# A change to a kernel

A Trainium2 kernel in raw Bass. Each change is traced through the code before it is run; then its result is given, and at the end why.

## The inputs

The reference program's inputs, by name, type and shape:

~~~text
x: float32 [8, 256, 512]
cond_2048: float32 [8, 512]
L0_cond_W_emb: float32 [512, 1024]
L0_cond_b_emb: float32 [1024]
L0_cond_g_norm: float32 [512]
L0_cond_W_qkv: float32 [512, 1536]
L0_cond_g_q: float32 [32]
L0_cond_g_k: float32 [32]
L0_cond_W_out: float32 [512, 512]
L1_cond_Wq: float32 [16, 256, 16]
L1_cond_Wk: float32 [16, 256, 16]
L1_cond_Wv: float32 [16, 256, 16]
L1_cond_Wo: float32 [256, 256]
~~~

## The kernel

This version passes the check below. Parts that the changes do not touch are left out, as marked.

~~~python
import concourse.bass as bass
from concourse import mybir
from contextlib import ExitStack
B, N, D, H, HD = 8, 256, 512, 16, 32
P = 128
NT = N // P
KC = D // P
G = 4
NG = H // G
NP = H // 2
S1, DK = 512, 16
ET, QT = N // P, S1 // P
SHIFT_ROW = 3 * HD
PAIR = 7 * HD
# ... lines 15 to 34 stand in the diff
ALU = mybir.AluOpType
AX = mybir.AxisListType
def at(batch, per_batch, more):
    return batch * per_batch + more
def wait(eng, sem, value):
    if not isinstance(value, int) or value > 0:
        eng.wait_ge(sem, value)
def settle(eng, count, batch):
    if not isinstance(batch, int):
        eng.sem_inc(count, 1)
def f32(ap):
    return ap.bitcast(F32)
def build(nc, x, cond, W_emb, b_emb, g_norm, W_qkv, g_q, g_k, W_out, L1_Wq, L1_Wk, L1_Wv, L1_Wo, out):
    ctx = ExitStack()
    with ctx:
        def sb(name, shape, dt=F32, where=ctx):
            return where.enter_context(nc.sbuf_tensor(name, shape, dt))
        def sem(name):
            return ctx.enter_context(nc.semaphore(name))
        wqkv_hi = sb("wqkv_hi", [P, KC, 3 * D], F32R)
        wqkv_lo = sb("wqkv_lo", [P, KC, 3 * D], F32R)
        wout_hi = sb("wout_hi", [P, KC, D], F32R)
        wout_lo = sb("wout_lo", [P, KC, D], F32R)
# ... lines 58 to 73 left out
        w_out_in = sb("w_out_in", [P, KC, D], F32, staging)
        w_emb_in = sb("w_emb_in", [P, KC, 2 * D], F32, staging)
        w_qkv_in = sb("w_qkv_in", [P, KC, 3 * D], F32, staging)
        rows_in = sb("rows_in", [12, P], F32, staging)
        cond_in = sb("cond_in", [B, D], F32, staging)
        staging.close()
        qk_split = sb("qk_split", [P, 2, NT, H, 3 * HD], F32R)
        q_stack = sb("q_stack", [SHIFT_ROW + 1, H, N], F32R)
        k_stack = sb("k_stack", [SHIFT_ROW + 1, H, N], F32R)
        qk_raw = sb("qk_raw", [P, NT, 2, D])
# ... lines 84 to 90 stand in the diff
        head_t = sb("head_t", [P, H])
        x_in = sb("x_in", [P, NT, D])
        x_ms = sb("x_ms", [P, NT])
# ... lines 94 to 99 stand in the diff
        maxima = sb("maxima", [P, 2, NT, H // 2])
        shift_T = [sb(f"shift_T{k}", [H, P], F32R) for k in range(2)]
        o_n = [sb(f"o_n{k}", [P, N]) for k in range(2)]
        ident_zero = o_n[0][:, 0:P]
        x1 = sb("x1", [P, NT, D])
# ... lines 105 to 121 left out
        ps_a, ps_b, ps_c = bank("ps_a"), bank("ps_b"), bank("ps_c")
        s_cond, s_rows, s_wemb, s_wout, s_wo1, s_w1, s_gains = map(
            sem, ["s_cond", "s_rows", "s_wemb", "s_wout", "s_wo1", "s_w1", "s_gains"])
        s_wqkv = [sem(f"s_wqkv{k}") for k in range(KC)]
        s_x, s_resid, s_mask, s_out = map(sem, ["s_x", "s_resid", "s_mask", "s_out"])
        s_shift = [sem(f"s_shift{k}") for k in range(2)]
        s_const, s_ident, s_condT, s_condT_sb, s_mod_ps, s_mod_b, s_mod, s_wsplit, s_w1sb, s_wo1sb, s_gain = map(
            sem, ["s_const", "s_ident", "s_condT", "s_condT_sb", "s_mod_ps", "s_mod_b", "s_mod", "s_wsplit",
                  "s_w1sb", "s_wo1sb", "s_gain"])
        s_whi, s_ones, s_wdiag = sem("s_whi"), sem("s_ones"), sem("s_wdiag")
        p_xT, p_qkv, p_stack, p_max, p_maxT, p_logit, p_o, p_wout = map(
# ... lines 133 to 140 stand in the diff
        v_xn, v_x, v_ms, v_nt, v_y, v_qkn, v_stack, v_max, v_shift, v_oy, v_o, v_x1 = map(
            sem, ["v_xn", "v_x", "v_ms", "v_nt", "v_y", "v_qkn", "v_stack", "v_max", "v_shift", "v_oy", "v_o",
                  "v_x1"])
        v_q1, v_k1, v_v1, v_score1, v_e1lo, v_head1, v_x2 = map(
# ... lines 145 to 150 stand in the diff
        block = ctx.enter_context(nc.Block())
        def steps(eng, step):
            step(None, None, None, None, 0)
            step(None, None, None, 0, 1)
# ... lines 155 to 226 left out
        def _(pool):
# ... lines 228 to 238 left out
            def copy(dst, src):
                return g.tensor_scalar(dst, src, 1.0, 0.0, ALU.mult, ALU.add)
# ... lines 241 to 256 left out
            def modulation(n):
                wait(pool, a_xnT, at(n, 4, 0))
                settle(pool, passed_pool, n)
                pool.wait_ge(s_mod, 2)
                g.tensor_copy(mod_cur[:], mod_all[:, n]).then_inc(g_mod, 1)
            def x_split(n):
                pool.wait_ge(a_xnT, at(n, 4, 4))
                settle(pool, passed_pool, n)
                if not isinstance(n, int) or n > 0:
                    pool.wait_ge(p_qkv, at(n, 6, 0))
                    settle(pool, passed_pool, n)
# ... lines 268 to 275 stand in the diff
            def split(f, j):
                t, k = j // 2, j % 2
                dst = qk_split[:, k, t]
                val = qk_raw[:, t, k].rearrange("p (h d) -> p h d", d=HD)
                lo, again = (1, 2) if k == 0 else (2, 1)
                pool.wait_ge(a_hi, at(f, 4, j + 1))
                g.tensor_tensor(dst[:, :, lo * HD:(lo + 1) * HD], val, f32(dst[:, :, 0:HD]),
                                ALU.subtract).then_inc(g_split, 1)
                copy(dst[:, :, again * HD:(again + 1) * HD], f32(dst[:, :, 0:HD])).then_inc(g_split, 1)
            def o_lo_part(b, grp):
                pool.wait_ge(a_ohi, at(b, NG, grp + 1))
                g.tensor_tensor(o_lo[:, grp], o_n[grp % 2][:], f32(o_hi[:, grp]), ALU.subtract).then_inc(g_olo, 1)
            def mask_bias(l):
                pool.wait_ge(s_mask, at(l, 16, 16))
                settle(pool, passed_pool, l)
                wait(pool, v_score1, at(l, 4, 0))
                settle(pool, passed_pool, l)
                g.tensor_scalar(pad_bias[:], mask_bc[:], -1.0, 1.0, ALU.mult, ALU.add).then_inc(g_pad0, 1)
                pool.wait_ge(g_pad0, at(l, 1, 1))
                settle(pool, passed_pool, l)
                g.tensor_scalar(pad_bias[:], pad_bias[:], NEG, 0.0, ALU.mult, ALU.add).then_inc(g_pad, 1)
            def k1_split(l):
                pool.wait_ge(v_k1, at(l, 1, 1))
                settle(pool, passed_pool, l)
                copy(k1, kv1[0:96]).then_inc(g_k1hi, 1)
# ... lines 301 to 303 left out
            def step(r, l, b, f, n):
                if f is not None and isinstance(f, int) and f == 0:
                    gains()
                    layer1_weights()
# ... lines 308 to 313 stand in the diff
                        k_gain(f, s // 2)
                    if f is not None and s in HI_SLOTS:
# ... lines 316 to 329 stand in the diff
            a = nc.scalar
            a.preload_act_table_set("natural_log_exp_and_others")
            act.wait_ge(s_const, 7)
            def weights_hi():
                for c in range(KC):
                    act.wait_ge(s_wqkv[c], 16)
                    a.activation(wqkv_hi[:, c], w_qkv_in[:, c], ACT.Copy).then_inc(s_whi, 1)
            def wout_hi_part():
                act.wait_ge(s_wdiag, KC)
                a.activation(wout_hi[:], w_out_in[:], ACT.Copy).then_inc(s_whi, 1)
# ... lines 340 to 346 stand in the diff
                act.wait_ge(a_xms, at(n, 2, 2))
                wait(act, v_x, at(n, 2, 0))
                a.activation(x_y[:], x_ms[:], ACT.Ln, bias=eps_col[:]).then_inc(a_xln, 1)
                act.wait_ge(a_xln, at(n, 1, 1))
                a.activation(x_y[:], x_y[:], ACT.Exp, scale=-0.5).then_inc(a_xy, 1)
            def modulate(n, j):
# ... lines 353 to 368 stand in the diff
                a.activation(head_y[:, j], head_ms[:, j], ACT.Ln, bias=eps_col[:]).then_inc(a_ln, 1)
                act.wait_ge(a_ln, at(f, 4, j + 1))
                a.activation(head_y[:, j], head_y[:, j], ACT.Exp, scale=-0.5).then_inc(a_y, 1)
            def qk_hi(f, j):
                t, k = j // 2, j % 2
                act.wait_ge(v_qkn, at(f, 4, j + 1))
                wait(act, p_stack, at(f, 4 * NG, 0))
                a.activation(qk_split[:, k, t, :, 0:HD], qk_raw[:, t, k].rearrange("p (h d) -> p h d", d=HD),
# ... lines 377 to 391 stand in the diff
                act.wait_ge(p_stack, at(f, 4 * NG, j + 1))
                a.activation(dst[0:SHIFT_ROW, grp * G:(grp + 1) * G, t * P:(t + 1) * P],
                             ps[0:SHIFT_ROW, :].rearrange("p (h n) -> p h n", h=G), ACT.Copy).then_inc(a_stack, 1)
            def exp(b, h):
                act.wait_ge(p_logit, at(b, H, h + 1))
                wait(act, p_o, at(b, H, h - 1) if h >= 2 else at(b, H, 0))
                a.activation(e[h % 2][:].rearrange("p t n -> p (t n)"), ps_logit[h % 2][:],
                             ACT.Exp).then_inc(a_e, 1)
            def o_reciprocal(b, pair):
                grp, k = pair // 2, pair % 2
                act.wait_ge(p_o, at(b, H, 2 * pair + 2))
                wait(act, g_olo, at(b, NG, grp - 1) if grp >= 2 else at(b, NG, 0))
                o = o_n[grp % 2][k * 2 * HD:(k + 1) * 2 * HD, :]
                a.activation(o, ps_o[pair % 2][2 * HD:4 * HD, 0:N], ACT.Ln).then_inc(a_oln, 1)
                act.wait_ge(a_oln, at(b, NP, pair + 1))
                a.activation(o, o, ACT.Exp, scale=-1.0).then_inc(a_oy, 1)
            def o_hi_part(b, grp):
                act.wait_ge(v_o, at(b, NP, 2 * grp + 2))
                wait(act, p_wout, at(b, 2, 0))
                a.activation(o_hi[:, grp], o_n[grp % 2][:], ACT.Copy).then_inc(a_ohi, 1)
# ... lines 412 to 426 left out
            def e1_hi_out(l, q):
                act.wait_ge(p_eT, at(l, 4, q + 1))
                wait(act, p_o1, at(l, 4, q))
                a.activation(e1_hi[:].rearrange("p t n -> p (t n)"), ps_b[:], ACT.Copy).then_inc(a_e1hi, 1)
            def sums1_out(l, q):
                act.wait_ge(p_o1, at(l, 4, q + 1))
                if q == 0:
                    act.wait_ge(g_k1lo, at(l, 1, 1))
                a.activation(sums1[:, q * P:(q + 1) * P], ps_c[0:4 * DK, 0:P], ACT.Copy).then_inc(a_sums, 1)
            def step(r, l, b, f, n):
                if n is not None and isinstance(n, int) and n == 0:
                    x_squares(n, 0)
                    x_squares(n, 1)
                    x_rsqrt(n)
                    weights_hi()
                if f is not None and isinstance(f, int) and f == 0:
                    wout_hi_part()
                for s in range(H):
                    if b is not None:
# ... lines 446 to 481 stand in the diff
                        if s == 9:
                            x_rsqrt(n)
                    if n is not None and s in XT_SLOTS:
                        modulate(n, XT_SLOTS[s])
                    if b is not None and s % 2 == 0 and s >= 2:
                        o_reciprocal(b, s // 2 - 1)
            steps(act, step)
        @block.vector
        def _(dve):
            v = nc.vector
            dve.wait_ge(s_condT, 1)
            v.tensor_copy(cond_T[:].rearrange("p b c -> p c b"),
                          ps_a[:, 0:KC * B].rearrange("p (c b) -> p c b", b=B)).then_inc(s_condT_sb, 1)
            v.tensor_copy(biasgain_T[:], ps_a[:, 64:76]).then_inc(s_condT_sb, 1)
            def all_modulations():
                dve.wait_ge(s_condT_sb, 2)
                dve.wait_ge(s_mod_ps, 1)
                v.tensor_tensor(mod_all[:].rearrange("p b c -> p c b"),
                                ps_b[:, 0:2 * KC * B].rearrange("p (c b) -> p c b", b=B),
                                biasgain_T[:, 0:8].unsqueeze(2).to_broadcast([P, 8, B]), ALU.add).then_inc(s_mod_b, 1)
# ... lines 502 to 520 left out
            def newton(y, ms, t, count, seen):
                v.tensor_tensor(t, y, y, ALU.mult).then_inc(count, 1)
                dve.wait_ge(count, seen(1))
                v.scalar_tensor_tensor(out=t, in0=ms, scalar=EPS, in1=t, op0=ALU.add, op1=ALU.mult).then_inc(count, 1)
                dve.wait_ge(count, seen(2))
                v.tensor_scalar(t, t, -0.5, 1.5, ALU.mult, ALU.add).then_inc(count, 1)
                dve.wait_ge(count, seen(3))
                return v.tensor_tensor(y, y, t, ALU.mult)
            def x_normalise(n):
                dve.wait_ge(a_xy, at(n, 1, 1))
                newton(x_y[:], x_ms[:], x_t[:], v_xn, lambda k: at(n, 4, k)).then_inc(v_xn, 1)
                dve.wait_ge(v_xn, at(n, 4, 4))
                for t in range(NT):
# ... lines 534 to 540 stand in the diff
                dve.wait_ge(a_y, at(f, 4, j + 1))
                newton(head_y[:, j], head_ms[:, j], head_t[:], v_nt, lambda m: at(f, 12, 3 * j + m)).then_inc(v_y, 1)
                dve.wait_ge(v_y, at(f, 4, j + 1))
                dve.wait_ge(a_raw, at(f, 4, j + 1))
                if k == 1:
                    dve.wait_ge(g_kgain, at(f, 2, t + 1))
                val = qk_raw[:, t, k].rearrange("p (h d) -> p h d", d=HD)
                v.tensor_tensor(val, val, head_y[:, j].unsqueeze(2).to_broadcast([P, H, HD]),
                                ALU.mult).then_inc(v_qkn, 1)
            def stack_out(f, j, ps):
                grp, k, t = j // 4, j // 2 % 2, j % 2
                dst = (q_stack, k_stack)[k]
                dve.wait_ge(p_stack, at(f, 4 * NG, j + 1))
                v.tensor_copy(dst[0:SHIFT_ROW, grp * G:(grp + 1) * G, t * P:(t + 1) * P],
                              ps[0:SHIFT_ROW, :].rearrange("p (h n) -> p h n", h=G)).then_inc(v_stack, 1)
            def row_max(b, h):
                dve.wait_ge(p_max, at(b, H, h + 1))
                v.tensor_reduce(maxima[:, h // 8, :, h % 8], ps_max[:].rearrange("p (t n) -> p t n", t=NT),
                                AX.X, ALU.max).then_inc(v_max, 1)
# ... lines 560 to 566 stand in the diff
                ps = ps_o[pair % 2]
                o = o_n[grp % 2][k * 2 * HD:(k + 1) * 2 * HD, :]
                sums, dens = ps[0:2 * HD, 0:N], ps[2 * HD:4 * HD, 0:N]
                v.scalar_tensor_tensor(out=dens, in0=dens, scalar=-1.0, in1=o, op0=ALU.mult,
                                       op1=ALU.mult).then_inc(v_oy, 1)
                v.tensor_tensor(o, sums, o, ALU.mult).then_inc(v_oy, 1)
                dve.wait_ge(v_oy, at(b, 2 * NP, 2 * pair + 2))
                v.scalar_tensor_tensor(out=o, in0=dens, scalar=2.0, in1=o, op0=ALU.add,
                                       op1=ALU.mult).then_inc(v_o, 1)
# ... lines 576 to 582 stand in the diff
                v.scalar_tensor_tensor(out=q1[32:64], in0=ps_c[32:64, :], scalar=-(DK ** -0.5),
                                       in1=f32(q1[32:64]), op0=ALU.mult, op1=ALU.subtract).then_inc(v_q1, 1)
            def k1_mask(l):
                dve.wait_ge(p_proj1, at(l, 2, 2))
                dve.wait_ge(s_mask, at(l, 16, 16))
                wait(dve, v_head1, at(l, 3, 0))
                v.tensor_tensor(kv1[0:96], ps_c[0:96, :], mask_bc[0:96, :], ALU.mult).then_inc(v_k1, 1)
            def v1_lo(l):
                dve.wait_ge(a_v1, at(l, 1, 1))
                v.tensor_tensor(v1[:, :, DK:2 * DK], ps_c[:, 0:QT * DK].rearrange("p (t d) -> p t d", d=DK),
                                f32(v1[:, :, 0:DK]), ALU.subtract).then_inc(v_v1, 1)
            def score1(l, q):
                dve.wait_ge(p_score1, at(l, 4, q + 1))
                dve.wait_ge(g_pad, at(l, 1, 1))
                wait(dve, p_eT, at(l, 4, q - 1) if q >= 2 else at(l, 4, 0))
                settle(dve, passed_dve, l)
                v.tensor_tensor_reduce(out=e1[q % 2][:], in0=ps_c[:], in1=pad_bias[:], scale=1.0, scalar=3e38,
                                       op0=ALU.add, op1=ALU.min, accum_out=min1[:, q:q + 1]).then_inc(v_score1, 1)
# ... lines 601 to 604 left out
            def head1_out(r):
# ... lines 606 to 611 left out
                v.tensor_tensor(head1_T, head1_T, mask_bc[0:2 * DK], ALU.mult).then_inc(v_head1, 1)
            def x2_out(r, t):
                dve.wait_ge(p_out1, at(r, 2, t + 1))
                v.tensor_tensor(x1[:, t], (ps_b, ps_c)[t][:], x1[:, t], ALU.add).then_inc(v_x2, 1)
            def step(r, l, b, f, n):
# ... lines 617 to 620 left out
                if f is not None and isinstance(f, int) and f == 0:
                    more_weights()
                for s in range(H):
                    if b is not None and s in MAX3_SLOTS:
                        row_max(b, MAX3_SLOTS[s][0])
                    if f is not None and s in MAX_SLOTS:
                        row_max(f, MAX_SLOTS[s][0])
                    if f is not None and s in NORM_SLOTS:
# ... lines 629 to 656 stand in the diff
                        stack_out(f, STACK_SLOTS[s][1], ps_b)
                    if s == 4 and b is not None:
                        shift_out(b, 1)
                    if l is not None and s == 0:
                        o_norm(l, NP - 1)
                    if b is not None and s % 2 == 0 and s >= 2:
                        o_norm(b, s // 2 - 1)
                    if n is not None and s == 10 and not (isinstance(n, int) and n == 0):
                        x_normalise(n)
                    if s == 14 and f is not None:
                        shift_out(f, 0)
            steps(dve, step)
        @block.tensor
        def _(pe):
            mm, tr = nc.tensor.matmul, nc.tensor.transpose
# ... lines 672 to 674 left out
            for c in range(KC):
                tr(ps_a[:, c * B:(c + 1) * B], cond_in[:, c * P:(c + 1) * P], ident[0:B, 0:B])
            tr(ps_a[:, 64:76], rows_in[0:12, :], ident[0:12, 0:12]).then_inc(s_condT, 1)
            def modulation_product():
                pe.wait_ge(s_condT_sb, 2)
                pe.wait_ge(s_wemb, 16 * KC)
                for m in range(2 * KC):
                    for c in range(KC):
                        ins = mm(ps_b[:, m * B:(m + 1) * B], w_emb_in[:, c, m * P:(m + 1) * P], cond_T[:, :, c],
                                 start=(c == 0), stop=(c == KC - 1))
                ins.then_inc(s_mod_ps, 1)
            def product3(ps, a_hi_, a_lo_, w_hi_, w_lo_, toks, cols, part):
                todo = [(a, w, c) for c in range(KC) for a, w in ((a_hi_, w_hi_), (a_lo_, w_hi_), (a_hi_, w_lo_))]
                half = len(todo) // 2
                for n in range(part * half, (part + 1) * half):
                    a, w, c = todo[n]
                    ins = mm(ps[:], a[:, c, toks], w[:, c, cols], start=(n == 0), stop=(n == len(todo) - 1))
                return ins
            freed = {"a": (s_condT_sb, 2), "b": (s_mod_b, 1), "c": None}
            def use(name, reader, value):
                if freed[name] is not None:
                    wait(pe, *freed[name])
# ... lines 697 to 703 stand in the diff
                        ins = tr(ps[:, c * N + t * P:c * N + (t + 1) * P],
                                 x_in[:, t, (2 * j + c) * P:(2 * j + c + 1) * P], ident)
                ins.then_inc(p_xT, 1)
            def qkv_product(f, j, part):
# ... lines 708 to 714 stand in the diff
                if part == 1:
# ... lines 716 to 724 stand in the diff
                grp, k, t = j // 4, j // 2 % 2, j % 2
                name = ("ab" if grp < NG - 1 else "bc")[j % 2]
                ps = use(name, (a_stack, v_stack)[j % 2], at(f, 8, j // 2 + 1))
                pe.wait_ge(g_split, at(f, 8, 2 * (2 * t + k) + 2))
                for h in range(G):
                    ins = tr(ps[0:SHIFT_ROW, h * P:(h + 1) * P].bitcast(F32R), qk_split[:, k, t, grp * G + h, :],
                             ident_r[:])
                ins.then_inc(p_stack, 1)
            def max_logits(b, h):
                wait(pe, v_max, at(b, H, h))
                pe.wait_ge(a_stack, at(b, 8, 2 * (h // G + 1)))
                pe.wait_ge(v_stack, at(b, 8, 2 * (h // G + 1)))
                for t in range(NT):
                    ins = mm(ps_max[:, t * N:(t + 1) * N], q_stack[0:SHIFT_ROW, h, t * P:(t + 1) * P],
# ... lines 739 to 745 stand in the diff
                wait(pe, a_e, at(b, H, h - 1))
                pe.wait_ge(s_shift[h // 8], at(b, 32, 32))
                for t in range(NT):
                    ins = mm(ps_logit[h % 2][:, t * N:(t + 1) * N], k_stack[:, h, t * P:(t + 1) * P],
                             q_stack[:, h, :], start=True, stop=True)
                ins.then_inc(p_logit, 1)
            def weighted_v(b, h):
                pair, odd = h // 2, h % 2
# ... lines 754 to 760 stand in the diff
                             start=(odd == 0 and t == 0), stop=(odd == 1 and t == NT - 1))
                ins.then_inc(p_o, 1)
            def project1(l, k):
                w, m = ((wq1, 112), (wk1, 96))[k]
                ps = use("c", (v_q1, v_k1)[k], at(l, 1, 1))
                pe.wait_ge(v_x1, at(l, 2, 2))
                for t in range(ET):
                    ins = mm(ps[0:m, :], w[:, t, :], x1[:, t, :], start=(t == 0), stop=(t == ET - 1))
                ins.then_inc(p_proj1, 1)
            def v1_T(l):
                ps = use("c", v_v1, at(l, 1, 1))
                pe.wait_ge(a_vT, at(l, 1, 1))
                settle(pe, passed_pe, l)
                for t in range(QT):
                    ins = tr(ps[:, t * DK:(t + 1) * DK], kv1[96:112, t * P:(t + 1) * P], ident[96:112, 96:112])
                ins.then_inc(p_vT, 1)
            def scores1(l, q):
                ps = use("c", v_score1, at(l, 4, q + 1))
# ... lines 779 to 781 left out
            def e1_transposes(l, q):
                ps = use("b", v_e1lo, at(l, 4, q + 1))
                pe.wait_ge(a_e1, at(l, 4, q + 1))
                for t in range(QT):
                    ins = tr(ps[:, t * P:(t + 1) * P], e1[q % 2][:, t * P:(t + 1) * P], ident)
                ins.then_inc(p_eT, 1)
            def weighted_v1(l, q):
                ps = use("c", a_sums, at(l, 4, q + 1))
                pe.wait_ge(v_e1lo, at(l, 4, q + 1))
                pe.wait_ge(v_v1, at(l, 1, 1))
                for t in range(QT):
                    mm(ps[:, 0:P], v1[:, t, :], e1_hi[:, t, :], start=(t == 0), stop=False)
                    ins = mm(ps[:, 0:P], v1[:, t, :], e1_lo[:, t, :], start=False, stop=(t == QT - 1))
                ins.then_inc(p_o1, 1)
            def out1(r, t):
                ps = use("bc"[t], v_x2, at(r, 2, t + 1))
                pe.wait_ge(v_head1, at(r, 3, 3))
                mm(ps[:], wo1[:, t * P:(t + 1) * P], head1_T, start=True, stop=True).then_inc(p_out1, 1)
            def step(r, l, b, f, n):
# ... lines 801 to 810 stand in the diff
                    pe.wait_ge(s_ones, 2)
                if l is not None and isinstance(l, int) and l == 0:
                    pe.wait_ge(s_wsplit, KC + 1)
                    pe.wait_ge(s_w1sb, 7)
                    pe.wait_ge(s_wo1sb, 1)
                for s in range(H):
                    def products(part):
                        if f is not None and s in QKV_SLOTS:
                            qkv_product(f, QKV_SLOTS[s], part)
                        if l is not None and s in WOUT_SLOTS:
                            out_product(l, WOUT_SLOTS[s], part)
                    def stacks(k):
                        if b is not None and s in STACK3_SLOTS:
                            stack(b, STACK3_SLOTS[s][k])
# ... lines 825 to 859 stand in the diff
                        batch = f if half == 0 else b
                        if batch is not None:
                            max_T(batch, half)
                    if n is not None and s in XT_SLOTS:
                        x_T(n, XT_SLOTS[s])
# ... lines 865 to 867 left out
_OUT = ((B, N, D), 'float32')
# ... lines 869 to 884 left out
~~~

## The check

Each version is built for the chip and then run in the instruction-level simulator with its race detector on. The run must end, and the outputs must be finite and agree with the reference within bounds. A version can fail by a data race, a semaphore race, a deadlock, NaN or inf, wrong values, a read of memory that it has not written, or a refusal by the build. The simulator fills memory that was never written with NaN and refuses most reads of bytes that still belong to an earlier tile. The race detector takes semaphore waits and drains, with what follows from them, as order. Queue order serves between TensorE's matmuls and transposes, except in the row-tile case below; on another engine it does not order a compute instruction's write after an earlier compute instruction's read, whatever the distance. It also counts as data races, when nothing orders them, two engines on one PSUM bank and 32-partition quadrant, reads included; two matmuls from different row tiles of one tiling mode into one bank and quadrant; and two Pool instructions in which different Q7 cores both read or both write the same 16 partitions, the cores being counted from each operand's start partition. A wait on an engine's compute instruction covers its earlier compute instructions. Most reads of SBUF or PSUM bytes last written under another tensor's name are refused, padding included.

## Change 1, to the kernel above

~~~diff
--- before.py
+++ after.py
@@ -15,20 +15,22 @@
 ODD = 3 * HD
 EPS = 1e-6
 NEG = 1e30
-QKV_SLOTS = {0: 0, 1: 1, 2: 2, 3: 3, 6: 4, 7: 5}
-WOUT_SLOTS = {4: 0, 5: 1}
+QKV_SLOTS = {0: 0, 1: 1, 2: 2, 3: 3, 4: 4, 5: 5}
+STACK_SLOTS = {6: (0, 1), 7: (2, 3), 8: (4, 5), 9: (6, 7), 10: (8, 9), 11: (10, 11)}
 STACK3_SLOTS = {0: (12, 13), 1: (14, 15)}
-STACK_SLOTS = {8: (0, 1), 9: (2, 3), 10: (4, 5), 11: (6, 7), 12: (8, 9), 13: (10, 11)}
+MAX_SLOTS = {8: (0, 1), 9: (2, 3), 10: (4,), 11: (5, 6), 12: (7,), 13: (8, 9), 14: (10,), 15: (11,)}
 MAX3_SLOTS = {2: (12, 13), 3: (14, 15)}
-MAX_SLOTS = {10: (0, 1), 11: (2, 3), 12: (4, 5), 13: (6, 7), 14: (8, 9), 15: (10, 11)}
 MAX_T_SLOTS = {4: 1, 14: 0}
-XT_SLOTS = {11: 0, 12: 1}
-PROJ1_SLOTS = {6: 0, 7: 1}
-SCORE1_SLOTS = {8: 0, 9: 1, 10: 2, 11: 3}
-E1T_SLOTS = {10: 0, 11: 1, 12: 2, 13: 3}
-PV1_SLOTS = {11: 0, 12: 1, 13: 2, 14: 3}
+XT_SLOTS = {12: 0, 13: 1}
+WOUT_SLOTS = {6: 0, 7: 1}
+PROJ1_SLOTS = {8: 0, 9: 1}
+SCORE1_SLOTS = {10: 0, 11: 1, 12: 2, 13: 3}
+E1T_SLOTS = {12: 0, 13: 1, 14: 2, 15: 3}
+PV1_SLOTS = {13: 0, 14: 1, 15: 2}
 NORM_SLOTS = {1: 0, 2: 1, 3: 2, 4: 3}
 HI_SLOTS = {2: 0, 3: 1, 4: 2, 5: 3}
+O_SPLIT_SLOTS = {6: 0, 9: 1, 13: 2}
+PLACE_SLOT = 14
 F32 = mybir.dt.float32
 F32R = mybir.dt.float32r
 ACT = mybir.ActivationFunctionType
@@ -84,7 +86,6 @@
         o_hi = sb("o_hi", [P, NG, N], F32R)
         o_lo = sb("o_lo", [P, NG, N], F32R)
         v_raw = sb("v_raw", [P, NT, D])
-        squares = v_raw[:, 0]
         e = [sb(f"e{k}", [P, NT, N]) for k in range(2)]
         head_ms = sb("head_ms", [P, 4, H])
         head_y = sb("head_y", [P, 4, H])
@@ -94,6 +95,7 @@
         x_y = sb("x_y", [P, NT])
         x_t = sb("x_t", [P, NT])
         xn_T = sb("xn_T", [P, KC, N])
+        squares = [xn_T[:, 2 * k:2 * k + 2].rearrange("p c n -> p (c n)") for k in range(2)]
         xn_hi = sb("xn_hi", [P, KC, N], F32R)
         xn_lo = sb("xn_lo", [P, KC, N], F32R)
         v_pad = sb("v_pad", [P, NT, NP, PAIR])
@@ -133,8 +135,8 @@
             sem, ["p_xT", "p_qkv", "p_stack", "p_max", "p_maxT", "p_logit", "p_o", "p_wout"])
         p_proj1, p_vT, p_score1, p_eT, p_o1, p_out1 = map(
             sem, ["p_proj1", "p_vT", "p_score1", "p_eT", "p_o1", "p_out1"])
-        a_xms, a_xln, a_xy, a_xnT, a_raw, a_sq, a_ln, a_y, a_v, a_vpad, a_hi, a_stack, a_e, a_ohi = map(
-            sem, ["a_xms", "a_xln", "a_xy", "a_xnT", "a_raw", "a_sq", "a_ln", "a_y", "a_v", "a_vpad", "a_hi",
+        a_xms, a_xln, a_xy, a_xnT, a_raw, a_sq, a_ln, a_y, a_v, a_hi, a_stack, a_e, a_ohi = map(
+            sem, ["a_xms", "a_xln", "a_xy", "a_xnT", "a_raw", "a_sq", "a_ln", "a_y", "a_v", "a_hi",
                   "a_stack", "a_e", "a_ohi"])
         a_oln, a_oy = map(sem, ["a_oln", "a_oy"])
         a_q1, a_vT, a_v1, a_e1, a_e1hi, a_sums = map(sem, ["a_q1", "a_vT", "a_v1", "a_e1", "a_e1hi", "a_sums"])
@@ -145,6 +147,7 @@
             sem, ["v_q1", "v_k1", "v_v1", "v_score1", "v_e1lo", "v_head1", "v_x2"])
         g_mod, g_xhi, g_xlo, g_kgain, g_split, g_olo = map(
             sem, ["g_mod", "g_xhi", "g_xlo", "g_kgain", "g_split", "g_olo"])
+        g_vpad = sem("g_vpad")
         g_pad0, g_pad, g_k1hi, g_k1lo = map(sem, ["g_pad0", "g_pad", "g_k1hi", "g_k1lo"])
         passed_pool, passed_sp, passed_dve, passed_pe = map(
             sem, ["passed_pool", "passed_sp", "passed_dve", "passed_pe"])
@@ -268,8 +271,19 @@
                 copy(xn_hi[:], xn_T[:]).then_inc(g_xhi, 1)
                 pool.wait_ge(g_xhi, at(n, 1, 1))
                 g.tensor_tensor(xn_lo[:], xn_T[:], f32(xn_hi[:]), ALU.subtract).then_inc(g_xlo, 1)
+            def v_place(f, part):
+                pool.wait_ge(a_v, at(f, 2, 2))
+                settle(pool, passed_pool, f)
+                wait(pool, p_o, at(f, H, -4) if part == 0 else at(f, H, 0))
+                settle(pool, passed_pool, f)
+                pairs = slice(0, 6) if part == 0 else slice(6, NP)
+                for t in range(NT):
+                    src = v_raw[:, t].rearrange("p (m k d) -> p m k d", k=2, d=HD)
+                    for k in range(2):
+                        ins = copy(v_pad[:, t, pairs, 4 * k * HD:(4 * k + 1) * HD], src[:, pairs, k])
+                ins.then_inc(g_vpad, 1)
             def k_gain(f, t):
-                pool.wait_ge(a_raw, at(f, 4, 2 * t + 2))
+                pool.wait_ge(a_sq, at(f, 4, 2 * t + 2))
                 k = qk_raw[:, t, 1].rearrange("p (h d) -> p h d", d=HD)
                 gain = gain_bc[:].unsqueeze(1).to_broadcast([P, H, HD])
                 g.tensor_tensor(k, k, gain, ALU.mult).then_inc(g_kgain, 1)
@@ -308,6 +322,8 @@
                 if n is not None and isinstance(n, int) and n == 0:
                     modulation(n)
                 for s in range(H):
+                    if b is not None and s == 0:
+                        v_place(b, 1)
                     if l is not None and s == 1:
                         o_lo_part(l, NG - 1)
                     if f is not None and s in (1, 3):
@@ -316,14 +332,16 @@
                         split(f, HI_SLOTS[s])
                     if l is not None and s == 4:
                         mask_bias(l)
-                    if l is not None and s == 7:
+                    if l is not None and s == 9:
                         k1_split(l)
-                    if b is not None and s in (6, 9, 13):
-                        o_lo_part(b, s // 4 - 1)
+                    if b is not None and s in O_SPLIT_SLOTS:
+                        o_lo_part(b, O_SPLIT_SLOTS[s])
                     if n is not None and s == 9 and not (isinstance(n, int) and n == 0):
                         modulation(n)
-                    if n is not None and s == 13:
+                    if n is not None and s == 14:
                         x_split(n)
+                    if f is not None and s == PLACE_SLOT:
+                        v_place(f, 0)
             steps(pool, step)
         @block.scalar
         def _(act):
@@ -340,7 +358,7 @@
             def x_squares(n, t):
                 act.wait_ge(s_x, at(n, 16, 16))
                 wait(act, v_x, at(n, 2, 0))
-                wait(act, g_xlo, at(n, 1, 0))
+                wait(act, v_ms, at(n, 4, 0))
                 a.activation(xn_T[:, 2 * t:2 * t + 2].rearrange("p c n -> p (c n)"), x_in[:, t], ACT.Square,
                              scale=D ** -0.5, accum_out=x_ms[:, t:t + 1]).then_inc(a_xms, 1)
             def x_rsqrt(n):
@@ -353,16 +371,21 @@
                 act.wait_ge(g_mod, at(n, 1, 1))
                 act.wait_ge(p_xT, at(n, 2, j + 1))
                 for c in (2 * j, 2 * j + 1):
-                    a.activation(xn_T[:, c], (ps_a, ps_b)[j][:, (c % 2) * N:(c % 2 + 1) * N], ACT.Identity,
+                    a.activation(xn_T[:, c], ps_a[:, (c % 2) * N:(c % 2 + 1) * N], ACT.Identity,
                                  scale=mod_cur[:, c:c + 1], bias=mod_cur[:, KC + c:KC + c + 1]).then_inc(a_xnT, 1)
             def qk_out(f, j):
                 t, k = j // 2, j % 2
                 act.wait_ge(p_qkv, at(f, 6, j + 1))
                 wait(act, g_split, at(f, 8, 0))
                 a.activation(qk_raw[:, t, k], ps_a[:], ACT.Copy).then_inc(a_raw, 1)
-                wait(act, v_ms, at(f, 4, j))
-                wait(act, a_vpad, at(f, 2, 0))
-                a.activation(squares, ps_a[:], ACT.Square, scale=HD ** -0.5).then_inc(a_sq, 1)
+            def qk_square(f, j):
+                t, k = j // 2, j % 2
+                act.wait_ge(a_raw, at(f, 4, j + 1))
+                if j < 2:
+                    act.wait_ge(g_xlo, at(f, 1, 1))
+                else:
+                    act.wait_ge(v_ms, at(f, 4, j - 1))
+                a.activation(squares[j % 2], qk_raw[:, t, k], ACT.Square, scale=HD ** -0.5).then_inc(a_sq, 1)
             def qk_rsqrt(f, j):
                 act.wait_ge(v_ms, at(f, 4, j + 1))
                 wait(act, v_qkn, at(f, 4, 0))
@@ -377,15 +400,8 @@
                              ACT.Copy).then_inc(a_hi, 1)
             def v_out(f, t):
                 act.wait_ge(p_qkv, at(f, 6, 5 + t))
-                act.wait_ge(v_ms, at(f, 4, 4))
+                wait(act, g_vpad, at(f, 2, 0))
                 a.activation(v_raw[:, t], ps_a[:], ACT.Copy).then_inc(a_v, 1)
-            def v_place(b, t):
-                act.wait_ge(a_v, at(b, 2, 2))
-                wait(act, p_o, at(b, H, 0))
-                src = v_raw[:, t].rearrange("p (m k d) -> p m k d", k=2, d=HD)
-                for k in range(2):
-                    ins = a.activation(v_pad[:, t, :, 4 * k * HD:(4 * k + 1) * HD], src[:, :, k], ACT.Copy)
-                ins.then_inc(a_vpad, 1)
             def stack_out(f, j, ps):
                 grp, k, t = j // 4, j // 2 % 2, j % 2
                 dst = (q_stack, k_stack)[k]
@@ -446,36 +462,37 @@
                         exp(b, s)
                     if s == 0 and l is not None:
                         o_reciprocal(l, NP - 1)
-                    if s == 0 and b is not None:
-                        v_place(b, 0)
-                        v_place(b, 1)
+                    if r is not None and s == 0:
+                        sums1_out(r, 3)
+                    if l is not None and s in PV1_SLOTS:
+                        sums1_out(l, PV1_SLOTS[s])
+                    if f is not None and QKV_SLOTS.get(s, 9) < 4:
+                        qk_out(f, QKV_SLOTS[s])
+                    if f is not None and 4 <= QKV_SLOTS.get(s, 9) < 6:
+                        v_out(f, QKV_SLOTS[s] - 4)
                     if b is not None and s in STACK3_SLOTS:
                         stack_out(b, STACK3_SLOTS[s][0], ps_b)
-                    if f is not None and s in NORM_SLOTS:
-                        qk_rsqrt(f, NORM_SLOTS[s])
-                    if l is not None and s == 1:
-                        o_hi_part(l, NG - 1)
-                    if f is not None and QKV_SLOTS.get(s, 9) < 4:
-                        qk_out(f, QKV_SLOTS[s])
-                    if f is not None and s in HI_SLOTS:
-                        qk_hi(f, HI_SLOTS[s])
-                    if f is not None and 4 <= QKV_SLOTS.get(s, 9) < 6:
-                        v_out(f, QKV_SLOTS[s] - 4)
                     if f is not None and s in STACK_SLOTS:
                         stack_out(f, STACK_SLOTS[s][0], ps_a)
-                    if b is not None and s in (6, 9, 13):
-                        o_hi_part(b, s // 4 - 1)
                     if l is not None:
-                        if s == 6:
+                        if s == 8:
                             q1_out(l)
-                        if s == 8:
+                        if s == 9:
                             v1_hi(l)
-                        if s in PV1_SLOTS:
-                            sums1_out(l, PV1_SLOTS[s])
                         if s in E1T_SLOTS:
                             e1_hi_out(l, E1T_SLOTS[s])
                         if s - 1 in SCORE1_SLOTS:
                             exp1(l, SCORE1_SLOTS[s - 1])
+                    if f is not None and s in NORM_SLOTS:
+                        qk_rsqrt(f, NORM_SLOTS[s])
+                    if f is not None and QKV_SLOTS.get(s, 9) < 4:
+                        qk_square(f, QKV_SLOTS[s])
+                    if l is not None and s == 1:
+                        o_hi_part(l, NG - 1)
+                    if f is not None and s in HI_SLOTS:
+                        qk_hi(f, HI_SLOTS[s])
+                    if b is not None and s in O_SPLIT_SLOTS:
+                        o_hi_part(b, O_SPLIT_SLOTS[s])
                     if n is not None and not (isinstance(n, int) and n == 0):
                         if s in (7, 8):
                             x_squares(n, s - 7)
@@ -534,7 +551,7 @@
                     v.tensor_scalar(x_in[:, t], x_in[:, t], x_y[:, t:t + 1], None, ALU.mult).then_inc(v_x, 1)
             def mean_squares(f, j):
                 dve.wait_ge(a_sq, at(f, 4, j + 1))
-                v.tensor_reduce(head_ms[:, j], squares.rearrange("p (h d) -> p h d", d=HD),
+                v.tensor_reduce(head_ms[:, j], squares[j % 2].rearrange("p (h d) -> p h d", d=HD),
                                 AX.X, ALU.add).then_inc(v_ms, 1)
             def qk_norm(f, j):
                 t, k = j // 2, j % 2
@@ -560,7 +577,7 @@
             def shift_out(batch, half):
                 dve.wait_ge(p_maxT, at(batch, 2, half + 1))
                 wait(dve, s_shift[half], at(batch, 32, 0))
-                v.tensor_scalar(shift_T[half][:], (ps_b, ps_c)[half][0:H, 0:P], -1.0, None, ALU.mult).then_inc(v_shift, 1)
+                v.tensor_scalar(shift_T[half][:], (ps_a, ps_c)[half][0:H, 0:P], -1.0, None, ALU.mult).then_inc(v_shift, 1)
             def o_norm(b, pair):
                 grp, k = pair // 2, pair % 2
                 dve.wait_ge(a_oy, at(b, NP, pair + 1))
@@ -576,7 +593,7 @@
             def x1_out(l, t):
                 dve.wait_ge(p_wout, at(l, 2, t + 1))
                 dve.wait_ge(s_resid, at(l, 16, 16))
-                v.tensor_tensor(x1[:, t], (ps_b, ps_c)[t][:], x1[:, t], ALU.add).then_inc(v_x1, 1)
+                v.tensor_tensor(x1[:, t], ps_c[:], x1[:, t], ALU.add).then_inc(v_x1, 1)
             def q1_lo(l):
                 dve.wait_ge(a_q1, at(l, 1, 1))
                 dve.wait_ge(a_vT, at(l, 1, 1))
@@ -629,28 +646,27 @@
                         qk_norm(f, NORM_SLOTS[s])
                     if f is not None and QKV_SLOTS.get(s, 9) < 4:
                         mean_squares(f, QKV_SLOTS[s])
-                    if r is not None and s == 0:
+                    if r is not None and s == 1:
                         head1_out(r)
                     if l is not None and s in WOUT_SLOTS:
                         x1_out(l, WOUT_SLOTS[s])
-                    if r is not None and s == 2:
+                    if r is not None and s == 3:
                         x2_out(r, 0)
                         x2_out(r, 1)
                     if l is not None:
-                        if s == 6:
+                        if s == 8:
                             q1_lo(l)
-                        if s == 7:
+                        if s == 9:
+                            v1_lo(l)
                             k1_mask(l)
-                        if s == 8:
-                            v1_lo(l)
                         if s in E1T_SLOTS:
                             e1_lo_out(l, E1T_SLOTS[s])
-                        if s in SCORE1_SLOTS:
-                            score1(l, SCORE1_SLOTS[s])
-                    if b is not None and s in MAX3_SLOTS:
-                        row_max(b, MAX3_SLOTS[s][1])
-                    if f is not None and s in MAX_SLOTS:
-                        row_max(f, MAX_SLOTS[s][1])
+                    for h in (MAX3_SLOTS.get(s, ())[1:] if b is not None else ()):
+                        row_max(b, h)
+                    for h in (MAX_SLOTS.get(s, ())[1:] if f is not None else ()):
+                        row_max(f, h)
+                    if l is not None and s in SCORE1_SLOTS:
+                        score1(l, SCORE1_SLOTS[s])
                     if b is not None and s in STACK3_SLOTS:
                         stack_out(b, STACK3_SLOTS[s][1], ps_c)
                     if f is not None and s in STACK_SLOTS:
@@ -697,7 +713,7 @@
                 freed[name] = (reader, value)
                 return {"a": ps_a, "b": ps_b, "c": ps_c}[name]
             def x_T(n, j):
-                ps = use("ab"[j], a_xnT, at(n, 4, 2 * j + 2))
+                ps = use("a", a_xnT, at(n, 4, 2 * j + 2))
                 pe.wait_ge(v_x, at(n, 2, 2))
                 for c in range(2):
                     for t in range(NT):
@@ -708,7 +724,7 @@
                 t = j // 2 if j < 4 else j - 4
                 k = j % 2 if j < 4 else 2
                 if part == 0:
-                    use("a", *((a_sq, at(f, 4, j + 1)) if j < 4 else (a_v, at(f, 2, j - 3))))
+                    use("a", *((a_raw, at(f, 4, j + 1)) if j < 4 else (a_v, at(f, 2, j - 3))))
                     pe.wait_ge(g_xlo, at(f, 1, 1))
                 ins = product3(ps_a, xn_hi, xn_lo, wqkv_hi, wqkv_lo, slice(t * P, (t + 1) * P),
                                slice(k * D, (k + 1) * D), part)
@@ -716,9 +732,9 @@
                     ins.then_inc(p_qkv, 1)
             def out_product(l, t, part):
                 if part == 0:
-                    use("bc"[t], v_x1, at(l, 2, t + 1))
+                    use("c", v_x1, at(l, 2, t + 1))
                     pe.wait_ge(g_olo, at(l, NG, NG))
-                ins = product3((ps_b, ps_c)[t], o_hi, o_lo, wout_hi, wout_lo, slice(t * P, (t + 1) * P), slice(0, D), part)
+                ins = product3(ps_c, o_hi, o_lo, wout_hi, wout_lo, slice(t * P, (t + 1) * P), slice(0, D), part)
                 if part == 1:
                     ins.then_inc(p_wout, 1)
             def stack(f, j):
@@ -739,7 +755,7 @@
                              k_stack[0:SHIFT_ROW, h, :], start=True, stop=True)
                 ins.then_inc(p_max, 1)
             def max_T(batch, half):
-                ps = use("bc"[half], v_shift, at(batch, 2, half + 1))
+                ps = use("ac"[half], v_shift, at(batch, 2, half + 1))
                 pe.wait_ge(v_max, at(batch, H, (half + 1) * (H // 2)))
                 tr(ps[0:H, 0:P], maxima[:, half].rearrange("p t h -> p (t h)"), ident).then_inc(p_maxT, 1)
             def logits(b, h):
@@ -754,7 +770,7 @@
                 if odd == 0:
                     wait(pe, v_o, at(b, NP, pair - 1))
                 pe.wait_ge(a_e, at(b, H, h + 1))
-                pe.wait_ge(a_vpad, at(b, 2, 2))
+                pe.wait_ge(g_vpad, at(b, 2, 1 if pair < 6 else 2))
                 for t in range(NT):
                     lhsT = v_pad[:, t, pair, odd * ODD:odd * ODD + P]
                     ins = mm(ps_o[pair % 2][:, 0:N], lhsT, e[h % 2][:, t, :],
@@ -801,10 +817,10 @@
                 if n is not None and isinstance(n, int) and n == 0:
                     modulation_product()
                 if b is not None:
-                    freed["a"] = (a_stack, at(b, 8, 6))
-                    freed["b"] = (v_shift, at(b, 2, 1))
+                    freed["a"] = (v_shift, at(b, 2, 1))
                 if r is not None:
-                    freed["c"] = (a_sums, at(r, 4, 4))
+                    freed["b"] = (v_e1lo, at(r, 4, 4))
+                    freed["c"] = (a_sums, at(r, 4, 3))
                 if f is not None and isinstance(f, int) and f == 0:
                     pe.wait_ge(s_wsplit, KC)
                 if b is not None and isinstance(b, int) and b == 0:
@@ -825,35 +841,37 @@
                         if f is not None and s in STACK_SLOTS:
                             stack(f, STACK_SLOTS[s][k])
                     def maxima_products(k):
-                        if b is not None and s in MAX3_SLOTS:
-                            max_logits(b, MAX3_SLOTS[s][k])
-                        if f is not None and s in MAX_SLOTS:
-                            max_logits(f, MAX_SLOTS[s][k])
+                        for h in (MAX3_SLOTS.get(s, ())[k:k + 1] if b is not None else ()):
+                            max_logits(b, h)
+                        for h in (MAX_SLOTS.get(s, ())[k:k + 1] if f is not None else ()):
+                            max_logits(f, h)
+                    if r is not None and s == 0:
+                        weighted_v1(r, 3)
+                    if l is not None and s in PV1_SLOTS:
+                        weighted_v1(l, PV1_SLOTS[s])
                     products(0)
                     if b is not None:
                         logits(b, s)
                     maxima_products(0)
                     products(1)
                     stacks(0)
+                    if l is not None and s == 9:
+                        v1_T(l)
+                    if l is not None and s in E1T_SLOTS:
+                        e1_transposes(l, E1T_SLOTS[s])
                     if b is not None and s >= 1:
                         weighted_v(b, s - 1)
                     if l is not None and s == 0:
                         weighted_v(l, H - 1)
-                    if r is not None and s == 2:
+                    if r is not None and s == 3:
                         out1(r, 0)
                         out1(r, 1)
+                    maxima_products(1)
                     if l is not None:
                         if s in PROJ1_SLOTS:
                             project1(l, PROJ1_SLOTS[s])
-                        if s == 8:
-                            v1_T(l)
-                        if s in PV1_SLOTS:
-                            weighted_v1(l, PV1_SLOTS[s])
-                        if s in E1T_SLOTS:
-                            e1_transposes(l, E1T_SLOTS[s])
                         if s in SCORE1_SLOTS:
                             scores1(l, SCORE1_SLOTS[s])
-                    maxima_products(1)
                     stacks(1)
                     if s in MAX_T_SLOTS:
                         half = MAX_T_SLOTS[s]
~~~

### Trace

1. Hunks in order.
- Slot tables: QKV now 0-5, STACK 6-11 (was 8-13), MAX 8-15, XT 12-13, WOUT 6-7, PROJ1 8-9, SCORE1 10-13, E1T 12-15, PV1 13-15 with q=3 moved to the next slot 0. O_SPLIT_SLOTS and PLACE_SLOT are added.
- `squares` moves from `v_raw` to two halves of `xn_T`.
- `a_vpad` goes and `g_vpad` comes. `v_place` moves to Pool in two parts, pairs 0-5 and 6-7.
- `k_gain` waits on `a_sq`.
- ACT: `x_squares` waits on `v_ms`, `modulate` reads only ps_a, `qk_square` is split off and reads `qk_raw`, `v_out` waits on `g_vpad`, and the step order changes.
- DVE: `mean_squares` indexes the halves, `shift_out` half 0 reads ps_a, `x1_out` reads ps_c, and the step order changes.
- PE: `x_T`, `qkv_product`, `out_product`, `max_T`, `weighted_v`, the `freed` resets and the step order change.

2. Squares in `xn_T`. Does `qk_square` overwrite data Pool still reads? For j<2 it waits `g_xlo, at(f, 1, 1)`, the increment of Pool's last read of `xn_T`. For j=2 it waits v_ms 4f+1, the read of half 0; for j=3, 4f+2. `x_squares(n)` waits v_ms 4n, all four reads of batch n-1. These lines close the place.

3. `qk_raw`. `k_gain(f,0)` scales k in place after `a_sq` 4f+2, so square j=1 has read it. `qk_norm` waits `a_y`, which follows `v_ms`, which follows `a_sq`. In slot 1 the chain is ACT square 1, Pool gain 0, DVE norm 1 in slot 2, with no cycle.

4. `v_place`. Part 0 runs at Pool slot 14 with `at(f, H, -4)`. For f=1 that is p_o 12: heads 0-11 of batch 0, pairs 0-5, have been read. For f=0 the value is -4 and the wait is skipped. Part 1 runs at the next slot 0 after p_o reaches 16b, which PE gives with `weighted_v(l, H - 1)` in slot 0. g_vpad goes 2f+1, then 2f+2, and `weighted_v` waits for 1 or 2 by pair. `v_out` waits g_vpad 2f before rewriting `v_raw`. The operands are SBUF only, [P,6,32] or [P,2,32], and legal for Pool. The initial fill of `v_pad` is in left-out lines.

5. PSUM banks. Bank a: qkv 0-5, even stacks 6-11, x_T 12-13, max_T half 0 in 14; the reset `(v_shift, at(b, 2, 1))` names that last reader. Bank b: stack3 in 0-1, out1 in 3, odd stacks 6-11, e1 transposes 12-15; the reset is v_e1lo 4r+4. Bank c: the last use before the step boundary is `weighted_v1(l, 2)` in slot 15, reset a_sums 4r+3, then q=3 in slot 0 and stack j=13 after it. Does r=None leave bank b stale? In the first steps the batches are integers and `freed` keeps the traced last reader, v_stack for j=11, so it does not.

6. Max logits. Head 0 in slot 8 needs a_stack and v_stack 8f+2, met by j=0..3 in slots 6-7. Head 4 in slot 10 needs j=4..7, slots 8-9. Head 8 in slot 13 needs j=8..11, slots 10-11. The half 0 transpose in slot 14 needs v_max 16f+8, met by head 7 in slot 12. This closes.

7. The stacks are now written two slots earlier. Buffers: `q_stack` and `k_stack` are single, [97, H, N], with no batch index. Who still reads batch b while f is being stacked? `logits(b, s)` is issued in slot s and reads `k_stack[:, h, ...]` and `q_stack[:, h, :]`.
- Slot 6, j=0,1: grp 0, k=0, q heads 0-3. Logits 0-6 are already issued. Closed.
- Slot 8, j=4,5: grp 1, q heads 4-7. PE issues `logits(b, 8)` before `stacks(0)`, so head 7 is past. p_stack comes from a later TensorE instruction, and matmuls complete in program order. Closed.
- Slot 10, j=8,9: grp = 8//4 = 2, k = 8//2%2 = 0, so dst is `q_stack[0:96, 8:12, t*128:(t+1)*128]`. PE has issued logits 0-10 only. Head 11 is issued in slot 11.
- Slot 11, j=10,11: k_stack heads 8-11, after `logits(b, 11)` in that slot. Closed.
The old table had j=8,9 in slot 12, behind head 11.

8. Is there a wait that holds the slot 10 write back? ACT's `stack_out(f, 8, ps_a)` has `act.wait_ge(p_stack, at(f, 4 * NG, j + 1))`, with f=1: p_stack 16+9=25. PE raises it in slot 10, before head 11's logits. The DVE copy for j=9 waits p_stack 26, raised by `stacks(1)` in slot 10, also before. Neither waits on p_logit.

9. Is there an order the other way? From `stacks(0)` of slot 10 to `logits(b, 11)`, PE passes `weighted_v(b, 9)` (a_e, g_vpad), `stacks(1)` with bank b's previous reader (v_stack for j=7) and g_split, then in slot 11 `logits` itself with `wait(pe, a_e, at(b, H, h - 1))` and s_shift. The a_e value is 16b+10, by exp of head 9, issued on ACT in slot 9, before the slot 10 stack_out. The first PE wait on a_stack for j=8 is `use("a")` for j=10, after `logits(b, 11)`. In slot 10 `maxima_products(0)` is head 4, needing a_stack and v_stack only through grp 1. So ACT and DVE writes of q_stack[0:96, 11, :] and the PE read of q_stack[:, 11, :] are unordered both ways. The bytes are the same, and batch 0's head 11 could be computed with batch 1's q.

10. When is this first met? The step with b=0, f=1, n=2 has l and r None, so the layer-1 reordering plays no part. The waits it needs in slots 0-10 were followed in steps 2 to 6 and close, so the pair is reached. Two steps earlier there is no b, hence no logits.

11. Remaining places, briefly. e1_hi for q is rewritten after p_o1 4l+q, with weighted_v1 placed at the start of slots 13-15 and next slot 0, ahead of the next transposes. Score q=2 waits p_eT 4l+1, issued on PE in slot 12 before `scores1(l, 2)`. No cycle appears.

12. Weighing: the only fault found is the q_stack overwrite of head 11 in slot 10, present on every schedule as an unordered pair and reported as a data race before values are compared. Wrong values would be its consequence. The forecast is a data race on `q_stack`.

Verdict before the run: it fails with a data race (chance of passing: 4 in 100).

### Result

The version failed with a data race.

~~~text
RaceCondition: Single-core race (core 0)
WRITE(q_stack) without proper synchronization with prior op READ(q_stack) which is PE instruction #389, but this WRITE is only synchronized with PE instructions through #381.
Prior Instruction I-3756 :  PE Matmult out=[dt.float32@ps_logit1_set+256:[[512, 128], [1, 256]]] in=[dt.float32r@q_stack_set+2816:[[4096, 97], [1, 256]], dt.float32r@k_stack_set+2944:[[4096, 97], [1, 128]]] start_tensor_calc=True stop_tensor_calc=True tile_size=(128, 128) tile_position=(0, 0)  update:S[p_logit]++1
Current Instruction I-844 : ACT Activation wait:S[p_stack]>=25 out=[dt.float32r@q_stack_set+2048:[[4096, 96], [256, 4], [1, 128]]] in=[dt.float32@ps_a_set:[[512, 96], [1, 512]], 0, 1, 0] func=ActivationFunctionType.Copy  update:S[a_stack]++1
~~~

## Trying a fix

Steps 7 to 9 found it: offset 2816 is head 11 (11 * 256), the ACT write at 2048 covers heads 8-11, and `S[p_stack]>=25` orders it only through PE #381, not #389. Both `stack_out` copies need `p_logit` past their group's last head.

~~~diff
--- before.py
+++ after.py
@@ -407,4 +407,5 @@
                 dst = (q_stack, k_stack)[k]
                 act.wait_ge(p_stack, at(f, 4 * NG, j + 1))
+                wait(act, p_logit, at(f, H, (grp + 1) * G - H))
                 a.activation(dst[0:SHIFT_ROW, grp * G:(grp + 1) * G, t * P:(t + 1) * P],
                              ps[0:SHIFT_ROW, :].rearrange("p (h n) -> p h n", h=G), ACT.Copy).then_inc(a_stack, 1)
@@ -569,4 +570,5 @@
                 dst = (q_stack, k_stack)[k]
                 dve.wait_ge(p_stack, at(f, 4 * NG, j + 1))
+                wait(dve, p_logit, at(f, H, (grp + 1) * G - H))
                 v.tensor_copy(dst[0:SHIFT_ROW, grp * G:(grp + 1) * G, t * P:(t + 1) * P],
                               ps[0:SHIFT_ROW, :].rearrange("p (h n) -> p h n", h=G)).then_inc(v_stack, 1)
~~~

For f=1 and group 2 the value is 12, raised by head 11 in slot 11. PE gets there on `a_e` from exp of head 9 and on bank b's reader for j=7, so neither held copy blocks it. Other groups wait for logits already issued, and f=0 asks for at most 0. The risk left is a layer-1 fault in later steps, hidden by the first; the printed waits show none. Chance of passing: 85 in 100.

The patched version passed the check.

The run confirms that the two waits close the race and that no layer-1 fault was hidden behind it; the patched version was not run on a chip. The patch cures the fault. For j other than 8 and 9 the `p_stack` wait already covers the head, so the new wait adds no order. Given up is the overlap of the j=8 and j=9 copies with head 11's logits. The DVE wait was not tested alone. Another place to mend is `STACK_SLOTS`, with j=8 and j=9 in slot 11, where `stacks(0)` stands behind head 11's logits, and j=10 and j=11 in slot 12 (not run).

## Why change 1 failed

The deciding rule comes from the code: a wait on `p_stack` covers PE only up to its increment, so a later logits product stays unordered. Before the change, `12: (8, 9)` put head 11's logits ahead of that increment, and the Trainium skill's tensor-engine page says matmuls complete in program order.

A chip would be exposed too, since the Trainium skill's overview calls unsynced concurrent access a real hazard. Head 11 could be computed from batch 1's q (not run).

The trace in hindsight. The forecast was right, and by the real cause. Steps 7 to 9 decided it, and they hold.

Step 10 placed the failure at b=0, f=1 with "l and r None"; the step calls after the first two are left out, so that part was inferred. The awaited count, 16+9, confirms f=1. Step 9's DVE write for j=9 is the same fault for the other token half; the message names the ACT write, and the patched version holds both back. Step 4 noted that the initial fill of `v_pad` is unprinted; the passing run leaves no complaint there.

To carry over. When a slot table moves the writes of a single-copy buffer earlier, take the highest head each write covers and check that the previous batch's last read of that head is issued before the increment the write waits for, or that another wait orders the write after that read.
